# FFN gate activation, attention ScalarE step order, first layer-norm reciprocal and expert weight-split placement reworked

A Trainium2 kernel in raw Bass, reviewed for correctness before it was run.

## The reference

~~~python
import numpy as np
import jax
import jax.numpy as jnp
def _softmax(x, axis=-1):
    return jax.nn.softmax(x, axis=axis)
def _gelu(x):
    return jax.nn.gelu(x, approximate=True)
def _silu(x):
    return jax.nn.silu(x)
def _sigmoid(x):
    return jax.nn.sigmoid(x)
def _layernorm(x, axis=-1, eps=1e-05):
    m = jnp.mean(x, axis=axis, keepdims=True)
    v = jnp.var(x, axis=axis, keepdims=True)
    return (x - m) / jnp.sqrt(v + eps)
def _scatter_add(tgt, idx, src, axis=0):
    return tgt.at[idx].add(src)
def _segment_sum(src, seg, n):
    return jax.ops.segment_sum(src, seg, n)
kernel_name = 'mk_xattn_ffn_d2_seqx_r8_d77269'
def setup_inputs(seed: int=0):
    np.random.seed(seed)
    _w = jnp.asarray
    def _rec_inputs():
        import jax
        import jax.numpy as jnp
        _rk = jax.random.key(seed)
        x = -0.000125 + 0.9999 * jax.random.normal(jax.random.fold_in(_rk, 1), (2, 256, 512), jnp.float32)
        _lenS = 256 - jax.random.randint(jax.random.fold_in(_rk, 7), (2,), 0, max(1, 256 // 4) + 1, jnp.int32)
        _lenS2 = 512 - jax.random.randint(jax.random.fold_in(_rk, 8), (2,), 0, max(1, 512 // 4) + 1, jnp.int32)
        _ctx_4096P = jax.random.normal(jax.random.fold_in(_rk, 11), (2, 16, 512), jnp.float32)
        _ctx_4096c = jax.random.dirichlet(jax.random.fold_in(_rk, 511), 0.3 * jnp.ones((16,), jnp.float32), (2, 512))
        _ctx_4096t = jnp.einsum('bsk,bkd->bsd', _ctx_4096c, _ctx_4096P)
        _ctx_4096t = _ctx_4096t * jax.lax.rsqrt(jnp.mean(jnp.square(_ctx_4096t)) + 1e-12) * 0.953939
        ctx_4096 = -5.72187e-05 + 0.999849 * (_ctx_4096t + 0.3 * jax.random.normal(jax.random.fold_in(_rk, 611), (2, 512, 512), jnp.float32))
        _validS = jnp.arange(256)[None, :] < _lenS[:, None]
        _validS2 = jnp.arange(512)[None, :] < _lenS2[:, None]
        _causal = jnp.tril(jnp.ones((256, 256), dtype=bool))
        mask_1x1xSxS2_ff0 = jnp.where(jnp.ones((1, 1, 256, 512), dtype=bool), 0.0, -1000000000.0).astype(jnp.float32)
        return (x, ctx_4096, mask_1x1xSxS2_ff0)
    x, ctx_4096, mask_1x1xSxS2_ff0 = _rec_inputs()
    def _L0_xattn_setup():
        import jax, jax.numpy as jnp
        import numpy as np
        QMIN = 0.0
        QMAX = 255.0
        def fake_quant(x, scale, zp):
            s = scale.reshape(())
            z = zp.reshape(())
            q = jnp.clip(jnp.round(x / s + z), QMIN, QMAX)
            return (q - z) * s
        key = jax.random.key(seed)
        k1, k2 = jax.random.split(key)
        B, M, K, N = (4, 256, 512, 512)
        x1 = jax.random.normal(k1, (B, M, K), dtype=jnp.float32)
        x2 = jax.random.normal(k2, (B, K, N), dtype=jnp.float32)
        x1_scale = jnp.full((1,), 8.0 / 255.0, dtype=jnp.float32)
        x1_zp = jnp.full((1,), 128.0, dtype=jnp.float32)
        x2_scale = jnp.full((1,), 8.0 / 255.0, dtype=jnp.float32)
        x2_zp = jnp.full((1,), 128.0, dtype=jnp.float32)
        return {'x1': x1, 'x2': x2, 'x1_scale': x1_scale, 'x1_zp': x1_zp, 'x2_scale': x2_scale, 'x2_zp': x2_zp}
    _L0_xattn_all = _L0_xattn_setup()
    _L0_xattn_in = {k: v for k, v in _L0_xattn_all.items() if k in ('x1_scale', 'x1_zp', 'x2_scale', 'x2_zp')}
    del _L0_xattn_all
    def _L0_ffn_setup():
        import jax, jax.numpy as jnp
        import numpy as np
        GROUP = 64
        def dequant_q40(w, s, out_features, in_features):
            msb = w >> 4
            lsb = (w & 15 ^ 8) - 8
            g = jnp.concatenate([msb, lsb], axis=1).reshape(-1, GROUP)
            deq = g.astype(s.dtype) * s[:, None]
            return deq.reshape(out_features, in_features)
        key = jax.random.key(seed)
        ks = jax.random.split(key, 7)
        dim, hidden = (512, 1376)
        B, S = (2, 256)
        def packed(k, din, dout):
            return jax.random.randint(k, (din * dout // GROUP // 2, GROUP), -128, 128, dtype=jnp.int32)
        def scales(k, din, dout):
            return (jax.random.uniform(k, (din * dout // GROUP,), dtype=jnp.float32) + 0.5) * 0.01
        x = jax.random.normal(ks[0], (B, S, dim), dtype=jnp.float32)
        w1 = packed(ks[1], dim, hidden)
        s1 = scales(ks[2], dim, hidden)
        w2 = packed(ks[3], hidden, dim)
        s2 = scales(ks[4], hidden, dim)
        w3 = packed(ks[5], dim, hidden)
        s3 = scales(ks[6], dim, hidden)
        return {'x': x, 'w1': w1, 's1': s1, 'w2': w2, 's2': s2, 'w3': w3, 's3': s3}
    _L0_ffn_all = _L0_ffn_setup()
    _L0_ffn_in = {k: v for k, v in _L0_ffn_all.items() if k in ('w1', 's1', 'w2', 's2', 'w3', 's3')}
    del _L0_ffn_all
    def _L1_xattn_setup():
        import jax, jax.numpy as jnp
        import numpy as np
        NUM_HEADS = 32
        NUM_KV_HEADS = 8
        HEAD_DIM = 128
        HIDDEN = 512
        EPS = 1e-05
        def rmsnorm(x, w, eps=EPS):
            xf = x.astype(jnp.float32)
            var = jnp.mean(xf * xf, axis=-1, keepdims=True)
            return w * (xf * jax.lax.rsqrt(var + eps)).astype(x.dtype)
        key = jax.random.key(seed)
        ks = jax.random.split(key, 10)
        B, Q, KV = (1, 128, 6404)
        s = 1.0 / np.sqrt(HIDDEN)
        return {'hidden_states': jax.random.normal(ks[0], (B, Q, HIDDEN), jnp.float32), 'cross_attention_states': jax.random.normal(ks[1], (B, KV, HIDDEN), jnp.float32), 'attention_mask': jnp.zeros((B, 1, Q, KV), jnp.float32), 'q_proj_w': jax.random.normal(ks[2], (NUM_HEADS * HEAD_DIM, HIDDEN), jnp.float32) * s, 'k_proj_w': jax.random.normal(ks[3], (NUM_KV_HEADS * HEAD_DIM, HIDDEN), jnp.float32) * s, 'v_proj_w': jax.random.normal(ks[4], (NUM_KV_HEADS * HEAD_DIM, HIDDEN), jnp.float32) * s, 'o_proj_w': jax.random.normal(ks[5], (HIDDEN, NUM_HEADS * HEAD_DIM), jnp.float32) * s, 'q_norm_w': jnp.ones((HEAD_DIM,), jnp.float32), 'k_norm_w': jnp.ones((HEAD_DIM,), jnp.float32)}
    _L1_xattn_all = _L1_xattn_setup()
    _L1_xattn_in = {k: v for k, v in _L1_xattn_all.items() if k in ('q_proj_w', 'k_proj_w', 'v_proj_w', 'o_proj_w', 'q_norm_w', 'k_norm_w')}
    del _L1_xattn_all
    def _L1_ffn_setup():
        import jax, jax.numpy as jnp
        import numpy as np
        NUM_EXPERTS = 8
        D_IN = 512
        D_OUT = 512
        key = jax.random.key(seed)
        k_x, k_gw, k_gb, k_ew, k_eb = jax.random.split(key, 5)
        x = jax.random.normal(k_x, (4, 256, D_IN), dtype=jnp.float32)
        gate_w = jax.random.normal(k_gw, (NUM_EXPERTS, D_IN), dtype=jnp.float32) * 0.02
        gate_b = jax.random.normal(k_gb, (NUM_EXPERTS,), dtype=jnp.float32) * 0.02
        expert_w = jax.random.normal(k_ew, (NUM_EXPERTS, D_OUT, D_IN), dtype=jnp.float32) * 0.02
        expert_b = jax.random.normal(k_eb, (NUM_EXPERTS, D_OUT), dtype=jnp.float32) * 0.02
        return {'x': x, 'gate_w': gate_w, 'gate_b': gate_b, 'expert_w': expert_w, 'expert_b': expert_b}
    _L1_ffn_all = _L1_ffn_setup()
    _L1_ffn_in = {k: v for k, v in _L1_ffn_all.items() if k in ('gate_w', 'gate_b', 'expert_w', 'expert_b')}
    del _L1_ffn_all
    return {'x': x, 'ctx_4096': ctx_4096, 'mask_1x1xSxS2_ff0': mask_1x1xSxS2_ff0, 'L0_xattn_x1_scale': _L0_xattn_in['x1_scale'], 'L0_xattn_x1_zp': _L0_xattn_in['x1_zp'], 'L0_xattn_x2_scale': _L0_xattn_in['x2_scale'], 'L0_xattn_x2_zp': _L0_xattn_in['x2_zp'], 'L0_ffn_w1': _L0_ffn_in['w1'], 'L0_ffn_s1': _L0_ffn_in['s1'], 'L0_ffn_w2': _L0_ffn_in['w2'], 'L0_ffn_s2': _L0_ffn_in['s2'], 'L0_ffn_w3': _L0_ffn_in['w3'], 'L0_ffn_s3': _L0_ffn_in['s3'], 'L1_xattn_q_proj_w': _L1_xattn_in['q_proj_w'], 'L1_xattn_k_proj_w': _L1_xattn_in['k_proj_w'], 'L1_xattn_v_proj_w': _L1_xattn_in['v_proj_w'], 'L1_xattn_o_proj_w': _L1_xattn_in['o_proj_w'], 'L1_xattn_q_norm_w': _L1_xattn_in['q_norm_w'], 'L1_xattn_k_norm_w': _L1_xattn_in['k_norm_w'], 'L1_ffn_gate_w': _L1_ffn_in['gate_w'], 'L1_ffn_gate_b': _L1_ffn_in['gate_b'], 'L1_ffn_expert_w': _L1_ffn_in['expert_w'], 'L1_ffn_expert_b': _L1_ffn_in['expert_b']}
def reference(x, ctx_4096, mask_1x1xSxS2_ff0, L0_xattn_x1_scale, L0_xattn_x1_zp, L0_xattn_x2_scale, L0_xattn_x2_zp, L0_ffn_w1, L0_ffn_s1, L0_ffn_w2, L0_ffn_s2, L0_ffn_w3, L0_ffn_s3, L1_xattn_q_proj_w, L1_xattn_k_proj_w, L1_xattn_v_proj_w, L1_xattn_o_proj_w, L1_xattn_q_norm_w, L1_xattn_k_norm_w, L1_ffn_gate_w, L1_ffn_gate_b, L1_ffn_expert_w, L1_ffn_expert_b):
    import jax
    import jax.numpy as jnp
    def _L0_xattn_ref(x1, x2, x1_scale, x1_zp, x2_scale, x2_zp):
        import jax, jax.numpy as jnp
        import numpy as np
        QMIN = 0.0
        QMAX = 255.0
        def fake_quant(x, scale, zp):
            s = scale.reshape(())
            z = zp.reshape(())
            q = jnp.clip(jnp.round(x / s + z), QMIN, QMAX)
            return (q - z) * s
        q1 = fake_quant(x1, x1_scale, x1_zp)
        q2 = fake_quant(x2, x2_scale, x2_zp)
        return jnp.matmul(q1, q2)
    def _L0_ffn_ref(x, w1, s1, w2, s2, w3, s3):
        import jax, jax.numpy as jnp
        import numpy as np
        GROUP = 64
        def dequant_q40(w, s, out_features, in_features):
            msb = w >> 4
            lsb = (w & 15 ^ 8) - 8
            g = jnp.concatenate([msb, lsb], axis=1).reshape(-1, GROUP)
            deq = g.astype(s.dtype) * s[:, None]
            return deq.reshape(out_features, in_features)
        dim = x.shape[-1]
        hidden = w1.shape[0] * w1.shape[1] * 2 // dim
        W1 = dequant_q40(w1, s1, hidden, dim)
        W3 = dequant_q40(w3, s3, hidden, dim)
        W2 = dequant_q40(w2, s2, dim, hidden)
        a = jnp.einsum('bsd,hd->bsh', x, W1)
        b = jnp.einsum('bsd,hd->bsh', x, W3)
        h = jax.nn.silu(a) * b
        return jnp.einsum('bsh,dh->bsd', h, W2)
    def _L1_xattn_ref(hidden_states, cross_attention_states, attention_mask, q_proj_w, k_proj_w, v_proj_w, o_proj_w, q_norm_w, k_norm_w):
        import jax, jax.numpy as jnp
        import numpy as np
        NUM_HEADS = 32
        NUM_KV_HEADS = 8
        HEAD_DIM = 128
        HIDDEN = 512
        EPS = 1e-05
        def rmsnorm(x, w, eps=EPS):
            xf = x.astype(jnp.float32)
            var = jnp.mean(xf * xf, axis=-1, keepdims=True)
            return w * (xf * jax.lax.rsqrt(var + eps)).astype(x.dtype)
        B, Q, _ = hidden_states.shape
        KV = cross_attention_states.shape[1]
        n_rep = NUM_HEADS // NUM_KV_HEADS
        q = (hidden_states @ q_proj_w.T).reshape(B, Q, NUM_HEADS, HEAD_DIM).transpose(0, 2, 1, 3)
        k = (cross_attention_states @ k_proj_w.T).reshape(B, KV, NUM_KV_HEADS, HEAD_DIM).transpose(0, 2, 1, 3)
        v = (cross_attention_states @ v_proj_w.T).reshape(B, KV, NUM_KV_HEADS, HEAD_DIM).transpose(0, 2, 1, 3)
        q = rmsnorm(q, q_norm_w)
        k = jnp.repeat(k, n_rep, axis=1)
        v = jnp.repeat(v, n_rep, axis=1)
        k = rmsnorm(k, k_norm_w)
        scale = 1.0 / np.sqrt(HEAD_DIM)
        scores = jnp.einsum('bhqd,bhkd->bhqk', q, k) * scale + attention_mask
        attn = jax.nn.softmax(scores.astype(jnp.float32), axis=-1).astype(q.dtype)
        out = jnp.einsum('bhqk,bhkd->bhqd', attn, v)
        out = out.transpose(0, 2, 1, 3).reshape(B, Q, NUM_HEADS * HEAD_DIM)
        return out @ o_proj_w.T
    def _L1_ffn_ref(x, gate_w, gate_b, expert_w, expert_b):
        import jax, jax.numpy as jnp
        import numpy as np
        NUM_EXPERTS = 8
        D_IN = 512
        D_OUT = 512
        orig_shape = x.shape
        xf = x.reshape(-1, x.shape[-1])
        gate_logits = xf @ gate_w.T + gate_b
        gates = jax.nn.softmax(gate_logits, axis=-1)
        selected = jnp.argmax(gates, axis=-1)
        out = jnp.zeros((xf.shape[0], expert_w.shape[1]), dtype=xf.dtype)
        for j in range(expert_w.shape[0]):
            yj = xf @ expert_w[j].T + expert_b[j]
            out = out + jnp.where((selected == j)[:, None], yj, 0.0)
        return out.reshape(*orig_shape[:-1], expert_w.shape[1])
    x = x + _L0_xattn_ref(_layernorm(x, axis=-1), ctx_4096, L0_xattn_x1_scale, L0_xattn_x1_zp, L0_xattn_x2_scale, L0_xattn_x2_zp)
    x = x + _L0_ffn_ref(_layernorm(x, axis=-1), L0_ffn_w1, L0_ffn_s1, L0_ffn_w2, L0_ffn_s2, L0_ffn_w3, L0_ffn_s3)
    x = x + _L1_xattn_ref(_layernorm(x, axis=-1), ctx_4096, mask_1x1xSxS2_ff0, L1_xattn_q_proj_w, L1_xattn_k_proj_w, L1_xattn_v_proj_w, L1_xattn_o_proj_w, L1_xattn_q_norm_w, L1_xattn_k_norm_w)
    x = x + _L1_ffn_ref(_layernorm(x, axis=-1), L1_ffn_gate_w, L1_ffn_gate_b, L1_ffn_expert_w, L1_ffn_expert_b)
    return x
_drawn_inputs = setup_inputs
def setup_inputs(seed=0):
    import zlib
    import numpy as np
    out = dict(_drawn_inputs(seed))
    spreads = {'L1_xattn_q_norm_w': (1.0, 0.6), 'L1_xattn_k_norm_w': (1.0, 0.6)}
    factors = {'L0_ffn_s1': 2.94,
     'L0_ffn_s2': 3.051,
     'L0_ffn_s3': 3.096,
     'L1_ffn_gate_b': 64.0,
     'L1_ffn_expert_b': 64.0,
     'L1_ffn_gate_w': 5.921,
     'L1_ffn_expert_w': 5.704}
    for name, (base, spread) in spreads.items():
        noise = np.random.default_rng([zlib.crc32(name.encode()), seed]).standard_normal(out[name].shape)
        drawn = base * np.exp(spread * noise) if base else spread * noise
        out[name] = jnp.asarray(drawn.astype(out[name].dtype))
    for name, factor in factors.items():
        out[name] = (out[name] * factor).astype(out[name].dtype)
    return out
~~~

## The kernel before

This version passed the check below.

Parts that the change does not touch are left out, as marked.

~~~python
from contextlib import ExitStack
import concourse.bass as bass
from concourse import mybir
ALU = mybir.AluOpType
ACT = mybir.ActivationFunctionType
AX = mybir.AxisListType
F32 = mybir.dt.float32
F16 = mybir.dt.float16
BF16 = mybir.dt.bfloat16
I32 = mybir.dt.int32
P = 128
B, S, S2, D = 2, 256, 512, 512
T = B * S // P
C = D // P
KT = S2 // P
HEADS, KV, HD = 32, 8, 128
REP = HEADS // KV
G = KV * B
QT = S // P
GROUP = 64
HIDDEN = 1376
HT = -(-HIDDEN // P)
EXPERTS = 8
EPS = 1e-5
W_SCALE = 64.0
P_SCALE = 1024.0
O_SCALE = 16.0
ROUND = 12582912.0
MID = 128.0
BIG = 3.0e38
CTX_T, WK, NAT, WV, WQ, WO, WE = [0, 2], [1, 3], [4, 5], [6, 7], 8, 16, 24
ITEMS = 32
ITEM = 2048
CUT_V, CUT_Q, CUT_O, CUT_E = 4, 6, 14, 22
FFN_INT, FFN_SC = 1024, 1536
def kernel_program(nc, x_in, stream, ffn_int, ffn_scale, mask_in, small_in, shift_in, ident_in, bias_in, out):
    with ExitStack() as ctx:
        def sem(name):
            return ctx.enter_context(nc.semaphore(name))
        arena = ctx.enter_context(nc.sbuf_tensor("arena", [P, 204 * 256], F32))
# ... lines 41 to 90 left out
        def sb(name, shape, dtype):
            return ctx.enter_context(nc.sbuf_tensor(name, shape, dtype))
# ... lines 93 to 119 left out
        bank = [ctx.enter_context(nc.psum_tensor(f"bank{i}", [P, 512], F32)) for i in range(8)]
# ... lines 121 to 133 left out
        ln_std = sem("ln_std")
        ln_rstd = sem("ln_rstd")
        xn_ready = sem("xn_ready")
        xT_turned = sem("xT_turned")
# ... lines 138 to 147 left out
        cross_used = sem("cross_used")
        n_proj = sem("n_proj")
        n_square = sem("n_square")
        n_sumsq = sem("n_sumsq")
        n_rms = sem("n_rms")
        n_inv = sem("n_inv")
        n_unit = sem("n_unit")
        n_turned = sem("n_turned")
        n_hi = sem("n_hi")
        n_lo = sem("n_lo")
        v_proj = sem("v_proj")
        v_cut_hi = sem("v_cut_hi")
        v_cut_lo = sem("v_cut_lo")
        nibbles = sem("nibbles")
        floated = sem("floated")
        w_scaled = sem("w_scaled")
        w13_cut_hi = sem("w13_cut_hi")
        w13_cut_lo = sem("w13_cut_lo")
        w2_cut_hi = sem("w2_cut_hi")
        w2_cut_lo = sem("w2_cut_lo")
        ab_done = sem("ab_done")
        exp_a = sem("exp_a")
        silu_step = sem("silu_step")
        h_ready = sem("h_ready")
        h_cut_hi = sem("h_cut_hi")
        h_cut_lo = sem("h_cut_lo")
        ffn_tile = sem("ffn_tile")
        ffn_out = sem("ffn_out")
        scored = sem("scored")
        masked = sem("masked")
        exped = sem("exped")
        inverted = sem("inverted")
        p_ready = sem("p_ready")
        p_turned = sem("p_turned")
        p_hi = sem("p_hi")
        p_lo = sem("p_lo")
        pv_done = sem("pv_done")
        o_hi = sem("o_hi")
        o_lo = sem("o_lo")
        o_group = sem("o_group")
        o_out = sem("o_out")
        logits = sem("logits")
        chosen = sem("chosen")
        choice_turned = sem("choice_turned")
# ... lines 192 to 196 left out
        def wait(eng, s, count):
            if not (isinstance(count, int) and count <= 0):
                eng.wait_ge(s, count)
        def item_of(cut):
# ... lines 201 to 203 left out
        def cut_target(cut, par):
# ... lines 205 to 209 left out
            return chunks(wv_hi[:, cut - CUT_V, :]), chunks(wv_lo[:, cut - CUT_V, :])
        def k_units(eng, step, after_first=None, after_third=None):
            for half in range(2):
                step(half, 0, 0)
# ... lines 214 to 228 left out
        def _(sp):
# ... lines 230 to 273 left out
            for t in range(T):
                sp.wait_ge(e_added, T * (EXPERTS - 1) + t + 1)
                sp.dma_start(out[t * P:(t + 1) * P, :], x_res[:, t, :]).then_inc(out_stored, 16)
            sp.wait_ge(out_stored, 16 * T)
        @block.gpsimd
        def _(pool):
            steps = [0]
            def then(ins):
                steps[0] += 1
                ins.then_inc(pool_step, 1)
                pool.wait_ge(pool_step, steps[0])
            pool.wait_ge(cst_ready, 1)
            pool.wait_ge(ln_rstd, 1)
            for t in range(T):
                then(nc.gpsimd.tensor_scalar(xn[:, t, :], x_res[:, t, :], ln_mv[:, t, 0:1], ln_r[:, t:t + 1],
                                             ALU.subtract, ALU.mult))
                then(nc.gpsimd.tensor_scalar(xn[:, t, :], xn[:, t, :], cst[:, 0:1], small[:, 1:2],
                                             ALU.mult, ALU.add))
                nc.gpsimd.tensor_scalar(xn[:, t, :], xn[:, t, :], 255.0, 0.0, ALU.min, ALU.max).then_inc(x_scaled, 1)
            for b in range(B):
                pool.wait_ge(ring_in[NAT[b] % 2], 16 * (NAT[b] // 2 + 1))
# ... lines 295 to 318 left out
        def _(act):
            def cut(c, par, target, scale):
                r = item_of(c) if isinstance(c, int) else c + 2
                act.wait_ge(ring_in[par], (r // 2 + 1) * 16 if isinstance(r, int) else 8 * (r - par) + 16)
                nc.scalar.activation(target, chunks(ring[:, par, :]), ACT.Copy, scale=scale).then_inc(cut_hi, 1)
            def layer_norm_std(stage, t0, t1):
                act.wait_ge(ln_stats, T * stage + t1)
                nc.scalar.activation(ln_sd[:, t0:t1], ln_mv[:, t0:t1, 1], ACT.Sqrt, bias=eps[:]).then_inc(ln_std, 1)
            def turned_x(stage):
                for t in range(T):
                    act.wait_ge(xT_turned, T * (stage - 1) + t + 1)
                    nc.scalar.activation(xT_hi[:, :, t * P:(t + 1) * P],
                                         bank[4 + t][:].rearrange("p (c n) -> p c n", c=C),
                                         ACT.Copy).then_inc(xT_cut_hi, 1)
            def norm_square(n, par, square):
                act.wait_ge(n_proj, n + 1)
                wait(act, n_sumsq, n - 1)
                nc.scalar.activation(square[:, par, :], bank[par][:], ACT.Square,
                                     scale=1.0 / W_SCALE).then_inc(n_square, 1)
                act.wait_ge(n_sumsq, n + 1)
                nc.scalar.activation(rms[:, par, :], sumsq[:, par, :], ACT.Sqrt, bias=eps[:],
                                     scale=1.0 / HD).then_inc(n_rms, 1)
            def norm_hi(n, par, target, weight):
                act.wait_ge(n_turned, n + 1)
                nc.scalar.activation(target, bank[2 + par][:].rearrange("p (h n) -> p h n", h=REP), ACT.Copy,
                                     scale=weight).then_inc(n_hi, 1)
            act.wait_ge(cst_ready, 1)
            layer_norm_std(0, 0, T)
# ... lines 347 to 363 left out
            act.wait_ge(const_in, 48)
            nc.scalar.activation(gate_hi[:], small[:, 24:56], ACT.Copy, scale=W_SCALE).then_inc(cst_ready, 1)
            for t in range(T):
                layer_norm_std(1, t, t + 1)
            def v_step(half, i, par):
                act.wait_ge(v_proj, 8 * half + i + 1)
                nc.scalar.activation(v_hi[:, REP * half:REP * half + REP, bass.ds(i * P, P)],
                                     bank[par][:].rearrange("p (h n) -> p h n", h=REP), ACT.Copy,
                                     scale=1.0 / W_SCALE).then_inc(v_cut_hi, 1)
            def to_float(j, par):
                act.wait_ge(nibbles, j + 1)
                wait(act, w13_cut_lo, j)
                nc.scalar.activation(w13_f, nib[:, 0:1024], ACT.Copy)
                wait(act, w2_cut_lo, j - 1)
                nc.scalar.activation(w2_f[par], nib[:, 1024:1536], ACT.Copy).then_inc(floated, 1)
            def w13_hi_part(j, par):
                act.wait_ge(w_scaled, j + 1)
                wait(act, ab_done, j - 1)
                nc.scalar.activation(w13_hi[par], w13_f, ACT.Copy, scale=W_SCALE).then_inc(w13_cut_hi, 1)
            def w2_hi_part(j, par):
                act.wait_ge(w_scaled, j + 1)
                wait(act, ffn_tile, j - 1)
                nc.scalar.activation(w2_hi[par], w2_f[par], ACT.Copy, scale=W_SCALE).then_inc(w2_cut_hi, 1)
            with act.Fori(0, 4) as m:
                v_step(0, 2 * m, 0)
                v_step(0, 2 * m + 1, 1)
            turned_x(1)
            to_float(0, 0)
            with act.Fori(0, 3) as m:
                v_step(1, 2 * m, 0)
                v_step(1, 2 * m + 1, 1)
            w13_hi_part(0, 0)
            w2_hi_part(0, 0)
            v_step(1, 6, 0)
            to_float(1, 1)
            v_step(1, 7, 1)
            w13_hi_part(1, 1)
            def ffn_step(j, par):
                if not (isinstance(j, int) and j + 2 >= HT):
                    to_float(j + 2, par)
                act.wait_ge(ab_done, j + 1)
                wait(act, h_ready, j)
                nc.scalar.activation(xn[:, 0, :], bank[2 * par][:], ACT.Exp, scale=-1.0 / W_SCALE).then_inc(exp_a, 1)
                act.wait_ge(h_ready, j + 1)
                wait(act, ffn_tile, j - 1)
                nc.scalar.activation(h_hi[par], xn[:, 3, :], ACT.Copy).then_inc(h_cut_hi, 1)
                if not (isinstance(j, int) and j + 2 >= HT):
                    w13_hi_part(j + 2, par)
                if not (isinstance(j, int) and j + 1 >= HT):
                    w2_hi_part(j + 1, 1 - par)
            ffn_step(0, 0)
            ffn_step(1, 1)
            with act.Fori(1, 4) as m:
                ffn_step(2 * m, 0)
                ffn_step(2 * m + 1, 1)
            for j in range(8, HT):
                ffn_step(j, j % 2)
            def q_cut(kv, par):
                wait(act, n_proj, 16 + 4 * kv - 4)
                cut(CUT_Q + kv, par, chunks(wq_hi[par]), W_SCALE)
            def q_target(flat, kv, t):
                base = kv * (B * REP * S) + (t // QT) * (REP * S)
                return flat[:, bass.ds(base, REP * S)].rearrange("p (h n) -> p h n", h=REP)[
                    :, :, (t % QT) * P:(t % QT + 1) * P]
            def q_tail(kv, t):
                norm_hi(16 + 4 * kv + t, t % 2, q_target(q_hi, kv, t), cst[:, 10:11])
            def q_group(kv, par):
                for t in range(T):
                    norm_square(16 + 4 * kv + t, t % 2, xn[:, 2:4, :])
                    if t:
                        q_tail(kv, t - 1)
                    elif not (isinstance(kv, int) and kv == 0):
                        q_tail(kv - 1, T - 1)
                    if t == 1 and not (isinstance(kv, int) and kv + 1 >= KV):
                        q_cut(kv + 1, 1 - par)
            for t in range(T):
                layer_norm_std(2, t, t + 1)
            q_cut(0, 0)
            turned_x(2)
            q_group(0, 0)
            q_group(1, 1)
            with act.Fori(1, 3) as m:
                q_group(2 * m, 0)
                q_group(2 * m + 1, 1)
            q_group(6, 0)
            q_group(7, 1)
            q_tail(7, T - 1)
            def o_hi_part(m, pair):
                act.wait_ge(pv_done, m + 1)
                nc.scalar.activation(q_hi[:, bass.ds(m * 512, 512)], bank[6 + pair][:], ACT.Copy,
                                     scale=O_SCALE / P_SCALE).then_inc(o_hi, 1)
            def attend(g, u):
                k = 8 * g + u
                first, last = isinstance(g, int) and g == 0, isinstance(g, int) and g == G
                if u == 0 and not (isinstance(g, int) and g < 2):
                    o_hi_part(2 * g - 3, 1)
                if u == 4 and not first:
                    o_hi_part(2 * g - 2, 0)
                if not last:
                    act.wait_ge(masked, k + 1)
                    nc.scalar.activation(xn[:, u % 4, :], xn[:, u % 4, :], ACT.Exp, bias=nmax[:, u % 4:u % 4 + 1],
                                         scale=-1.0, accum_out=psum_p[:, u % 4:u % 4 + 1]).then_inc(exped, 1)
                if not (first and u < 3) and not (last and u >= 3):
                    w = (u + 5) % 8
                    act.wait_ge(p_turned, k - 2)
                    if u >= 3:
                        wait(act, pv_done, 2 * g + w // 4 - 1)
                    else:
                        wait(act, pv_done, 2 * g - 2)
                    pair, h, qt = w // 4, w // 2 % 2, w % 2
                    nc.scalar.activation(pT_hi[pair][:, :, h * S + qt * P:h * S + (qt + 1) * P],
                                         bank[4 + w % 2][:].rearrange("p (k n) -> p k n", k=KT),
                                         ACT.Copy, scale=P_SCALE).then_inc(p_hi, 1)
            for u in range(8):
                attend(0, u)
            for u in range(8):
                attend(1, u)
            with act.Fori(2, G) as g:
                for u in range(8):
                    attend(g, u)
            for u in range(8):
                attend(G, u)
            o_hi_part(2 * G - 1, 1)
            def o_cut(kv, par):
                wait(act, o_group, kv - 1)
                cut(CUT_O + kv, par, chunks(wo_hi[par]), W_SCALE)
            def e_cut(j, par):
                wait(act, e_unit, T * (j - 1))
                cut(CUT_E + j, par, chunks(wq_hi[par]), W_SCALE)
            o_cut(0, 0)
            o_cut(1, 1)
            with act.Fori(1, KV // 2) as m:
                o_cut(2 * m, 0)
                o_cut(2 * m + 1, 1)
            e_cut(0, 0)
            e_cut(1, 1)
            for t in range(T):
                layer_norm_std(3, t, t + 1)
            turned_x(3)
            with act.Fori(1, EXPERTS // 2) as m:
                e_cut(2 * m, 0)
                e_cut(2 * m + 1, 1)
        @block.vector
        def _(dve):
            steps = [0]
            def then(ins):
                steps[0] += 1
                ins.then_inc(dve_step, 1)
                dve.wait_ge(dve_step, steps[0])
            def cut(c, par, hi, lo, scale):
                dve.wait_ge(cut_hi, c + 1)
                nc.vector.scalar_tensor_tensor(lo, chunks(ring[:, par, :]), scale, hi, ALU.mult,
                                               ALU.subtract).then_inc(cut_lo, 1)
            def cut_k(c):
                hi, lo = cut_target(c, 0)
                cut(c, item_of(c) % 2, hi, lo, 1.0 if c in (0, 2) else W_SCALE)
            def layer_norm_stats(t):
                then(nc.vector.bn_stats(ln_st[:, t, :], x_res[:, t, :]))
                nc.vector.bn_aggr(ln_mv[:, t, :], ln_st[:, t, :]).then_inc(ln_stats, 1)
            def layer_norm_out(stage, t):
                dve.wait_ge(ln_std, 1 + T * (stage - 1) + t + 1)
                then(nc.vector.reciprocal(ln_r[:, t:t + 1], ln_sd[:, t:t + 1]))
                nc.vector.tensor_scalar(xn[:, t, :], x_res[:, t, :], ln_mv[:, t, 0:1], ln_r[:, t:t + 1],
                                        ALU.subtract, ALU.mult).then_inc(xn_ready, 1)
            def turned_x(stage):
                for t in range(T):
                    dve.wait_ge(xT_cut_hi, T * (stage - 1) + t + 1)
                    nc.vector.tensor_tensor(xT_lo[:, :, t * P:(t + 1) * P],
                                            bank[4 + t][:].rearrange("p (c n) -> p c n", c=C),
                                            xT_hi[:, :, t * P:(t + 1) * P], ALU.subtract).then_inc(xT_cut_lo, 1)
            def norm_scale(n, par, square, unit):
                dve.wait_ge(n_square, n + 1)
                nc.vector.tensor_reduce(sumsq[:, par, :], square[:, par, :].rearrange("p (h n) -> p h n", h=REP),
                                        AX.X, ALU.add).then_inc(n_sumsq, 1)
                dve.wait_ge(n_rms, n + 1)
                nc.vector.reciprocal(inv_rms[:, par, :], rms[:, par, :]).then_inc(n_inv, 1)
                dve.wait_ge(n_inv, n + 1)
                wait(dve, n_turned, n - 1)
# ... lines 542 to 546 left out
            def norm_lo(n, par, hi, lo, weight):
                dve.wait_ge(n_hi, n + 1)
                nc.vector.scalar_tensor_tensor(lo, bank[2 + par][:].rearrange("p (h n) -> p h n", h=REP), weight,
                                               hi, ALU.mult, ALU.subtract).then_inc(n_lo, 1)
            nc.vector.memset(ones_b[:], 1.0)
            nc.vector.memset(eps[:], EPS)
            dve.wait_ge(const_in, 48)
            nc.vector.tensor_copy(ident_b[:], ident[:])
            then(nc.vector.reciprocal(cst[:, 0:1], small[:, 0:1]))
            nc.vector.reciprocal(cst[:, 1:2], small[:, 2:3])
            nc.vector.tensor_tensor(cst[:, 2:3], small[:, 0:1], small[:, 2:3], ALU.mult)
            nc.vector.tensor_scalar(cst[:, 3:4], small[:, 1:2], -1.0, MID, ALU.mult, ALU.add)
            then(nc.vector.tensor_scalar(cst[:, 4:5], small[:, 3:4], -1.0, MID, ALU.mult, ALU.add))
            then(nc.vector.tensor_tensor(cst[:, 5:6], cst[:, 3:4], cst[:, 4:5], ALU.mult))
            then(nc.vector.tensor_scalar(cst[:, 5:6], cst[:, 5:6], float(S2), None, ALU.mult))
            nc.vector.tensor_scalar(cst[:, 10:12], small[:, 4:6], float(HD) ** -0.25, None,
                                    ALU.mult).then_inc(cst_ready, 1)
            dve.wait_ge(x_loaded, 16)
            for t in range(T):
                layer_norm_stats(t)
            dve.wait_ge(ln_std, 1)
            nc.vector.reciprocal(ln_r[:], ln_sd[:]).then_inc(ln_rstd, 1)
            cut_k(0)
            cut_k(1)
            def k_tail(half, i, par):
                hs = slice(REP * half, REP * half + REP)
                norm_lo(8 * half + i, par, kT_hi[:, hs, bass.ds(i * P, P)], kT_lo[:, hs, bass.ds(i * P, P)],
                        cst[:, 11:12])
            def k_step(half, i, par):
                norm_scale(8 * half + i, par, k_square, k_unit)
                if isinstance(i, int) and i == 0:
                    if half:
                        quantise()
                        k_tail(half - 1, 7, 1)
                else:
                    k_tail(half, i - 1, 1 - par)
            def quantise():
                for t in range(T):
                    dve.wait_ge(x_scaled, t + 1)
                    then(nc.vector.tensor_scalar(q1[:, t, :], xn[:, t, :], ROUND, ROUND + MID, ALU.add,
                                                 ALU.subtract))
                    nc.vector.tensor_reduce(row_sum[:, t:t + 1], q1[:, t, :], AX.X, ALU.add).then_inc(q1_ready, 1)
                for b in range(B):
                    dve.wait_ge(nat_scaled, b + 1)
                    nc.vector.tensor_scalar(q2[:, b, :, :], chunks(ring[:, NAT[b] % 2, :]), ROUND, ROUND + MID,
                                            ALU.add, ALU.subtract).then_inc(q2_ready, 1)
            k_units(dve, k_step, lambda: cut_k(2), lambda: cut_k(3))
            k_tail(1, 7, 1)
# ... lines 595 to 599 left out
            cut_k(4)
            then(nc.vector.tensor_scalar(row_term[:], row_sum[:], cst[:, 4:5], cst[:, 5:6], ALU.mult, ALU.add))
            for b in range(B):
                dve.wait_ge(col_sum, b + 1)
                then(nc.vector.tensor_scalar(col_term[:, b, :], bank[4 + b][:], cst[:, 3:4], None, ALU.mult))
            for t in range(T + 1):
                if t < T:
# ... lines 607 to 618 left out
            def v_step(half, i, par):
                hs = slice(REP * half, REP * half + REP)
                dve.wait_ge(v_cut_hi, 8 * half + i + 1)
                nc.vector.scalar_tensor_tensor(v_lo[:, hs, bass.ds(i * P, P)],
                                               bank[par][:].rearrange("p (h n) -> p h n", h=REP), 1.0 / W_SCALE,
                                               v_hi[:, hs, bass.ds(i * P, P)], ALU.mult,
                                               ALU.subtract).then_inc(v_cut_lo, 1)
            def unpack(j, par):
                dve.wait_ge(ffn_in[par], 16 * (j + 2 - par))
# ... lines 628 to 639 left out
            def w13_lo_part(j, par):
                dve.wait_ge(w13_cut_hi, j + 1)
                nc.vector.scalar_tensor_tensor(w13_lo[par], w13_f, W_SCALE, w13_hi[par], ALU.mult,
                                               ALU.subtract).then_inc(w13_cut_lo, 1)
            def w2_lo_part(j, par):
                dve.wait_ge(w2_cut_hi, j + 1)
                nc.vector.scalar_tensor_tensor(w2_lo[par], w2_f[par], W_SCALE, w2_hi[par], ALU.mult,
                                               ALU.subtract).then_inc(w2_cut_lo, 1)
            with dve.Fori(0, 4) as m:
                v_step(0, 2 * m, 0)
                v_step(0, 2 * m + 1, 1)
            turned_x(1)
            unpack(0, 0)
            with dve.Fori(0, 3) as m:
                v_step(1, 2 * m, 0)
                v_step(1, 2 * m + 1, 1)
            w13_lo_part(0, 0)
            w2_lo_part(0, 0)
            unpack(1, 1)
            v_step(1, 6, 0)
            v_step(1, 7, 1)
            w13_lo_part(1, 1)
            def ffn_step(j, par):
                if not (isinstance(j, int) and j + 2 >= HT):
                    unpack(j + 2, par)
                dve.wait_ge(exp_a, j + 1)
                wait(dve, silu_step, 3 * j)
                nc.vector.tensor_scalar(xn[:, 0, :], xn[:, 0, :], 1.0, None, ALU.add).then_inc(silu_step, 1)
                dve.wait_ge(silu_step, 3 * j + 1)
                nc.vector.reciprocal(xn[:, 1, :], xn[:, 0, :]).then_inc(silu_step, 1)
                dve.wait_ge(silu_step, 3 * j + 2)
                nc.vector.tensor_tensor(xn[:, 2, :], bank[2 * par][:], xn[:, 1, :], ALU.mult).then_inc(silu_step, 1)
                dve.wait_ge(silu_step, 3 * j + 3)
                wait(dve, h_cut_lo, j)
                nc.vector.scalar_tensor_tensor(xn[:, 3, :], xn[:, 2, :], W_SCALE ** -2, bank[2 * par + 1][:],
                                               ALU.mult, ALU.mult).then_inc(h_ready, 1)
                dve.wait_ge(h_cut_hi, j + 1)
                nc.vector.tensor_tensor(h_lo[par], xn[:, 3, :], h_hi[par], ALU.subtract).then_inc(h_cut_lo, 1)
                if not (isinstance(j, int) and j + 2 >= HT):
                    w13_lo_part(j + 2, par)
                if not (isinstance(j, int) and j + 1 >= HT):
                    w2_lo_part(j + 1, 1 - par)
            ffn_step(0, 0)
            ffn_step(1, 1)
            with dve.Fori(1, 4) as m:
                ffn_step(2 * m, 0)
                ffn_step(2 * m + 1, 1)
            for j in range(8, HT):
                ffn_step(j, j % 2)
            def residual(stage, done, per, banks, scale):
                for t in range(T + 1):
                    if t < T:
                        dve.wait_ge(done, per + t)
                        then(nc.vector.scalar_tensor_tensor(x_res[:, t, :], banks[t][:], scale, x_res[:, t, :],
                                                            ALU.mult, ALU.add))
                        layer_norm_stats(t)
                    if t:
                        layer_norm_out(stage, t - 1)
            residual(2, ffn_out, 1, bank[4:8], 1.0 / W_SCALE)
# ... lines 699 to 706 left out
            def q_group(kv, par):
                for t in range(T):
                    norm_scale(16 + 4 * kv + t, t % 2, xn[:, 2:4, :], xn[:, 0:2, :])
                    if t:
                        q_tail(kv, t - 1)
                    elif not (isinstance(kv, int) and kv == 0):
                        q_tail(kv - 1, T - 1)
                    if t == 1 and not (isinstance(kv, int) and kv + 1 >= KV):
                        q_cut(kv + 1, 1 - par)
            q_cut(0, 0)
# ... lines 717 to 725 left out
            def o_lo_part(m, pair):
                dve.wait_ge(o_hi, m + 1)
                nc.vector.scalar_tensor_tensor(q_lo[:, bass.ds(m * 512, 512)], bank[6 + pair][:],
                                               O_SCALE / P_SCALE, q_hi[:, bass.ds(m * 512, 512)], ALU.mult,
                                               ALU.subtract).then_inc(o_lo, 1)
            def attend(g, u):
                k = 8 * g + u
# ... lines 733 to 737 left out
                if not (first and u < 2) and not (last and u > 1):
                    wait(dve, exped, k - 1)
                if not last:
                    dve.wait_ge(scored, k + 1)
# ... lines 742 to 744 left out
                if not (first and u < 2) and not (last and u > 1):
                    v = (u + 2) % 4
                    nc.vector.reciprocal(inv_p[:, v:v + 1], psum_p[:, v:v + 1]).then_inc(inverted, 1)
                if not last:
                    nc.vector.tensor_tensor_reduce(xn[:, u % 4, :], bank[u % 4][:], mask[:, u % 2, :], -1.0, BIG,
                                                   ALU.add, ALU.min, nmax[:, u % 4:u % 4 + 1]).then_inc(masked, 1)
                if not (first and u < 3) and not (last and u >= 3):
                    w = (u + 5) % 8
# ... lines 753 to 755 left out
                    nc.vector.scalar_tensor_tensor(pT_lo[pair][:, :, cols],
                                                   bank[4 + w % 2][:].rearrange("p (k n) -> p k n", k=KT), P_SCALE,
                                                   pT_hi[pair][:, :, cols], ALU.mult,
                                                   ALU.subtract).then_inc(p_lo, 1)
            for u in range(8):
                attend(0, u)
# ... lines 762 to 769 left out
            def o_cut(kv, par):
                cut(CUT_O + kv, par, chunks(wo_hi[par]), chunks(wo_lo[par]), W_SCALE)
            def e_cut(j, par):
                cut(CUT_E + j, par, chunks(wq_hi[par]), chunks(wq_lo[par]), W_SCALE)
            with dve.Fori(0, KV // 2) as m:
                o_cut(2 * m, 0)
                o_cut(2 * m + 1, 1)
            e_cut(0, 0)
            e_cut(1, 1)
            dve.wait_ge(cst_ready, 2)
            then(nc.vector.scalar_tensor_tensor(gate_lo[:], small[:, 24:56], W_SCALE, gate_hi[:], ALU.mult,
                                                ALU.subtract))
            residual(3, o_out, 1, bank[0:4], 1.0 / (W_SCALE * O_SCALE))
            turned_x(3)
            gate_bias, index = small[:, 8:16], small[:, 16:24]
            for t in range(T):
                dve.wait_ge(logits, T)
                then(nc.vector.scalar_tensor_tensor(lg[:, t, :], bank[0][:, t * EXPERTS:(t + 1) * EXPERTS],
                                                    1.0 / W_SCALE, gate_bias, ALU.mult, ALU.add))
            then(nc.vector.tensor_reduce(top[:], lg[:], AX.X, ALU.max))
            for t in range(T):
                then(nc.vector.tensor_scalar(cand[:, t, :], lg[:, t, :], top[:, t:t + 1], float(EXPERTS),
                                             ALU.is_lt, ALU.mult))
                then(nc.vector.tensor_tensor(cand[:, t, :], cand[:, t, :], index, ALU.add))
            then(nc.vector.tensor_reduce(first[:], cand[:], AX.X, ALU.min))
            for t in range(T):
                then(nc.vector.tensor_scalar(onehot[:, t, :], index, first[:, t:t + 1], None, ALU.is_equal))
                nc.vector.tensor_scalar(onehot_s[:, t, :], onehot[:, t, :], 1.0 / W_SCALE, None,
                                        ALU.mult).then_inc(chosen, 1)
            bias_hl = [wo_hi[0][0:EXPERTS, 0:D], wo_lo[0][0:EXPERTS, 0:D]]
            dve.wait_ge(bias_loaded, 16)
            then(nc.vector.tensor_scalar(bias_hl[0], bias_f[:], W_SCALE, None, ALU.mult))
            then(nc.vector.scalar_tensor_tensor(bias_hl[1], bias_f[:], W_SCALE, bias_hl[0], ALU.mult, ALU.subtract))
            dve.wait_ge(choice_turned, 1)
            nc.vector.tensor_copy(oneT, bank[1][0:EXPERTS, :].rearrange("e (t n) -> e t n", t=T)).then_inc(
                choice_T, 1)
            for t in range(T):
                dve.wait_ge(bias_out, t + 1)
                nc.vector.scalar_tensor_tensor(x_res[:, t, :], bank[2 + t % 2][:], 1.0 / W_SCALE,
                                               x_res[:, t, :], ALU.mult, ALU.add).then_inc(bias_added, 1)
            dve.wait_ge(bias_added, T)
            def expert(j):
                for t in range(T):
                    dve.wait_ge(e_unit, T * j + t + 1)
                    wait(dve, e_added, T * (j - 1) + t + 1)
                    nc.vector.scalar_tensor_tensor(x_res[:, t, :], bank[4 + t][:], onehot_s[:, t, bass.ds(j, 1)],
                                                   x_res[:, t, :], ALU.mult, ALU.add).then_inc(e_added, 1)
            expert(0)
            expert(1)
            with dve.Fori(1, EXPERTS // 2) as m:
                e_cut(2 * m, 0)
                expert(2 * m)
                e_cut(2 * m + 1, 1)
                expert(2 * m + 1)
        @block.tensor
        def _(pe):
            def three(out_ap, pairs, start=True, stop=True):
                n = 0
                for (w_hi, w_lo), (m_hi, m_lo) in pairs:
                    for w, m in ((w_hi, m_hi), (w_hi, m_lo), (w_lo, m_hi)):
                        mm = nc.tensor.matmul(out_ap, w, m, start=start and n == 0,
                                              stop=stop and n == 3 * len(pairs) - 1, skip_group_check=True)
                        n += 1
                return mm
            def turn_x(stage):
                for t in range(T):
                    pe.wait_ge(xn_ready, T * (stage - 1) + t + 1)
                    for c in range(C):
                        mm = nc.tensor.transpose(bank[4 + t][:, c * P:(c + 1) * P], xn[:, t, c * P:(c + 1) * P],
                                                 ident[:])
                    mm.then_inc(xT_turned, 1)
            def norm_turn(n, par, unit):
                pe.wait_ge(n_unit, n + 1)
                wait(pe, n_lo, n - 1)
                for h in range(REP):
# ... lines 845 to 852 left out
            def k_step(half, i, par):
# ... lines 854 to 857 left out
                kv_project(i, par, half, wk_hi, wk_lo).then_inc(n_proj, 1)
                if not (isinstance(n, int) and n == 0):
                    norm_turn(n - 1, 1 - par, k_unit)
            pe.wait_ge(const_in, 48)
            k_units(pe, k_step, None, lambda: pe.wait_ge(cut_lo, 3))
            norm_turn(15, 1, k_unit)
            for t in range(T):
# ... lines 865 to 899 left out
            def ffn_ab(j, par):
                pe.wait_ge(w13_cut_lo, j + 1)
                wait(pe, h_ready, j - 1)
                for mat in range(2):
                    mm = three(bank[2 * par + mat][:],
# ... lines 905 to 908 left out
            def ffn_down(j, par, start=False, stop=False):
                pe.wait_ge(h_cut_lo, j + 1)
                pe.wait_ge(w2_cut_lo, j + 1)
                for t in range(T):
# ... lines 913 to 953 left out
            def attend(g, u):
                k = 8 * g + u
                first, last = isinstance(g, int) and g == 0, isinstance(g, int) and g == G
                if not last:
                    wait(pe, masked, k - 3)
                    h, qt = u // 2, u % 2
                    off = g * (REP * S) + h * S + qt * P
# ... lines 961 to 991 left out
            def o_step(kv, par, start=False, stop=False):
# ... lines 993 to 1002 left out
                if not stop:
                    mm.then_inc(o_group, 1)
            pe.wait_ge(masked, 8 * G)
            pe.wait_ge(o_lo, 2 * G)
            o_step(0, 0, start=True)
# ... lines 1008 to 1014 left out
            for t in range(T):
                pe.wait_ge(xT_cut_lo, 3 * T + t + 1 - T)
                tok = slice(t * P, (t + 1) * P)
                three(bank[0][:, t * EXPERTS:(t + 1) * EXPERTS],
                      [((xT_hi[:, c, tok], xT_lo[:, c, tok]),
                        (gate_hi[:, c * EXPERTS:(c + 1) * EXPERTS], gate_lo[:, c * EXPERTS:(c + 1) * EXPERTS]))
                       for c in range(C)]).then_inc(logits, 1)
            def expert(j, par):
                pe.wait_ge(cut_lo, CUT_E + j + 1)
                for t in range(T):
# ... lines 1025 to 1050 left out
def kernel(**inputs):
# ... lines 1052 to 1096 left out
    args = [nc.dram_tensor(f"in_{k}", v.shape, mb.dt.from_np(v.dtype), kind="ExternalInput").ap()
            for k, v in arrays.items()]
    out = nc.dram_tensor("out", (B * S, D), mb.dt.float32, kind="ExternalOutput").ap()
# ... lines 1100 to 1103 left out
~~~

## The change

The FFN gate now comes from one ScalarE `Silu` activation instead of an exponential followed by an add, a reciprocal and a product on VectorE. Its intermediate and the product `h` alternate between two slots of `xn` by parity. In attention, ScalarE evacuates the transposed probabilities of an earlier unit before it takes the exponential of the current one, so that VectorE and TensorE get their operand sooner. The first layer norm refines its reciprocal standard deviation with one Newton step, because that value feeds a rounding quantiser. In the expert loop, VectorE splits the next expert's weights after the first token tile of the current expert, so that TensorE finds them ready.

~~~diff
--- before.py
+++ after.py
@@ -165,10 +165,9 @@
         w13_cut_lo = sem("w13_cut_lo")
         w2_cut_hi = sem("w2_cut_hi")
         w2_cut_lo = sem("w2_cut_lo")
         ab_done = sem("ab_done")
-        exp_a = sem("exp_a")
-        silu_step = sem("silu_step")
+        silu_a = sem("silu_a")
         h_ready = sem("h_ready")
         h_cut_hi = sem("h_cut_hi")
         h_cut_lo = sem("h_cut_lo")
         ffn_tile = sem("ffn_tile")
@@ -401,13 +400,13 @@
             def ffn_step(j, par):
                 if not (isinstance(j, int) and j + 2 >= HT):
                     to_float(j + 2, par)
                 act.wait_ge(ab_done, j + 1)
-                wait(act, h_ready, j)
-                nc.scalar.activation(xn[:, 0, :], bank[2 * par][:], ACT.Exp, scale=-1.0 / W_SCALE).then_inc(exp_a, 1)
+                wait(act, h_ready, j - 1)
+                nc.scalar.activation(xn[:, par, :], bank[2 * par][:], ACT.Silu, scale=1.0 / W_SCALE).then_inc(silu_a, 1)
                 act.wait_ge(h_ready, j + 1)
                 wait(act, ffn_tile, j - 1)
-                nc.scalar.activation(h_hi[par], xn[:, 3, :], ACT.Copy).then_inc(h_cut_hi, 1)
+                nc.scalar.activation(h_hi[par], xn[:, 2 + par, :], ACT.Copy).then_inc(h_cut_hi, 1)
                 if not (isinstance(j, int) and j + 2 >= HT):
                     w13_hi_part(j + 2, par)
                 if not (isinstance(j, int) and j + 1 >= HT):
                     w2_hi_part(j + 1, 1 - par)
@@ -458,12 +457,8 @@
                 if u == 0 and not (isinstance(g, int) and g < 2):
                     o_hi_part(2 * g - 3, 1)
                 if u == 4 and not first:
                     o_hi_part(2 * g - 2, 0)
-                if not last:
-                    act.wait_ge(masked, k + 1)
-                    nc.scalar.activation(xn[:, u % 4, :], xn[:, u % 4, :], ACT.Exp, bias=nmax[:, u % 4:u % 4 + 1],
-                                         scale=-1.0, accum_out=psum_p[:, u % 4:u % 4 + 1]).then_inc(exped, 1)
                 if not (first and u < 3) and not (last and u >= 3):
                     w = (u + 5) % 8
                     act.wait_ge(p_turned, k - 2)
                     if u >= 3:
@@ -473,8 +468,12 @@
                     pair, h, qt = w // 4, w // 2 % 2, w % 2
                     nc.scalar.activation(pT_hi[pair][:, :, h * S + qt * P:h * S + (qt + 1) * P],
                                          bank[4 + w % 2][:].rearrange("p (k n) -> p k n", k=KT),
                                          ACT.Copy, scale=P_SCALE).then_inc(p_hi, 1)
+                if not last:
+                    act.wait_ge(masked, k + 1)
+                    nc.scalar.activation(xn[:, u % 4, :], xn[:, u % 4, :], ACT.Exp, bias=nmax[:, u % 4:u % 4 + 1],
+                                         scale=-1.0, accum_out=psum_p[:, u % 4:u % 4 + 1]).then_inc(exped, 1)
             for u in range(8):
                 attend(0, u)
             for u in range(8):
                 attend(1, u)
@@ -564,9 +563,13 @@
             dve.wait_ge(x_loaded, 16)
             for t in range(T):
                 layer_norm_stats(t)
             dve.wait_ge(ln_std, 1)
-            nc.vector.reciprocal(ln_r[:], ln_sd[:]).then_inc(ln_rstd, 1)
+            then(nc.vector.reciprocal(ln_r[:], ln_sd[:]))
+            then(nc.vector.tensor_tensor(first[:], ln_r[:], ln_r[:], ALU.mult))
+            then(nc.vector.scalar_tensor_tensor(first[:], ln_mv[:, :, 1], eps[:], first[:], ALU.add, ALU.mult))
+            then(nc.vector.tensor_scalar(first[:], first[:], -0.5, 1.5, ALU.mult, ALU.add))
+            nc.vector.tensor_tensor(ln_r[:], ln_r[:], first[:], ALU.mult).then_inc(ln_rstd, 1)
             cut_k(0)
             cut_k(1)
             def k_tail(half, i, par):
                 hs = slice(REP * half, REP * half + REP)
@@ -661,21 +664,14 @@
             w13_lo_part(1, 1)
             def ffn_step(j, par):
                 if not (isinstance(j, int) and j + 2 >= HT):
                     unpack(j + 2, par)
-                dve.wait_ge(exp_a, j + 1)
-                wait(dve, silu_step, 3 * j)
-                nc.vector.tensor_scalar(xn[:, 0, :], xn[:, 0, :], 1.0, None, ALU.add).then_inc(silu_step, 1)
-                dve.wait_ge(silu_step, 3 * j + 1)
-                nc.vector.reciprocal(xn[:, 1, :], xn[:, 0, :]).then_inc(silu_step, 1)
-                dve.wait_ge(silu_step, 3 * j + 2)
-                nc.vector.tensor_tensor(xn[:, 2, :], bank[2 * par][:], xn[:, 1, :], ALU.mult).then_inc(silu_step, 1)
-                dve.wait_ge(silu_step, 3 * j + 3)
-                wait(dve, h_cut_lo, j)
-                nc.vector.scalar_tensor_tensor(xn[:, 3, :], xn[:, 2, :], W_SCALE ** -2, bank[2 * par + 1][:],
-                                               ALU.mult, ALU.mult).then_inc(h_ready, 1)
+                dve.wait_ge(silu_a, j + 1)
+                wait(dve, h_cut_lo, j - 1)
+                nc.vector.scalar_tensor_tensor(xn[:, 2 + par, :], xn[:, par, :], 1.0 / W_SCALE,
+                                               bank[2 * par + 1][:], ALU.mult, ALU.mult).then_inc(h_ready, 1)
                 dve.wait_ge(h_cut_hi, j + 1)
-                nc.vector.tensor_tensor(h_lo[par], xn[:, 3, :], h_hi[par], ALU.subtract).then_inc(h_cut_lo, 1)
+                nc.vector.tensor_tensor(h_lo[par], xn[:, 2 + par, :], h_hi[par], ALU.subtract).then_inc(h_cut_lo, 1)
                 if not (isinstance(j, int) and j + 2 >= HT):
                     w13_lo_part(j + 2, par)
                 if not (isinstance(j, int) and j + 1 >= HT):
                     w2_lo_part(j + 1, 1 - par)
@@ -807,21 +803,21 @@
                 dve.wait_ge(bias_out, t + 1)
                 nc.vector.scalar_tensor_tensor(x_res[:, t, :], bank[2 + t % 2][:], 1.0 / W_SCALE,
                                                x_res[:, t, :], ALU.mult, ALU.add).then_inc(bias_added, 1)
             dve.wait_ge(bias_added, T)
-            def expert(j):
+            def expert(j, following=None):
                 for t in range(T):
+                    if t == 1 and following is not None:
+                        e_cut(*following)
                     dve.wait_ge(e_unit, T * j + t + 1)
                     wait(dve, e_added, T * (j - 1) + t + 1)
                     nc.vector.scalar_tensor_tensor(x_res[:, t, :], bank[4 + t][:], onehot_s[:, t, bass.ds(j, 1)],
                                                    x_res[:, t, :], ALU.mult, ALU.add).then_inc(e_added, 1)
             expert(0)
-            expert(1)
             with dve.Fori(1, EXPERTS // 2) as m:
-                e_cut(2 * m, 0)
-                expert(2 * m)
-                e_cut(2 * m + 1, 1)
-                expert(2 * m + 1)
+                expert(2 * m - 1, (2 * m, 0))
+                expert(2 * m, (2 * m + 1, 1))
+            expert(EXPERTS - 1)
         @block.tensor
         def _(pe):
             def three(out_ap, pairs, start=True, stop=True):
                 n = 0
~~~

## The check

The check is the build for the chip, then a run in the instruction-level simulator with its race detector on. The run must end, and the outputs must be finite and agree with the reference within bounds. The ways it can end:

A. it passes
B. a data race: two accesses to the same memory (SBUF, PSUM or DRAM) that nothing orders, a PSUM bank conflict among them
C. a semaphore race: a wait that different increments can meet, or an increment or clear that is not ordered with a wait and can change what the wait sees
D. deadlock or hang: instructions wait on each other for ever, whether the build finds the cycle, the simulator stops, or the run times out
E. NaN or inf turns up in an output or on the way
F. wrong values: finite, but they differ from the reference by more than the check allows
G. a read of memory that was never written or still holds another tile's data, or an access out of bounds
H. the build refuses the kernel: no space, an operand or instruction that the hardware rules do not allow, or a check of the builder such as low-precision accumulation
I. the chip stops the program with an error

## The review, before the run

**FFN, riskiest for buffers.** ScalarE writes `xn[:, par, :]`, and VectorE reads it after `dve.wait_ge(silu_a, j + 1)`. The slot is rewritten two steps later behind `wait(act, h_ready, j - 1)`, which covers the VectorE read of step j-2. For j = 0 and 1 the count is at most 0 and the wait is skipped, since the slots are fresh.

`xn[:, 2 + par, :]` is written by VectorE and read by ScalarE after `h_ready >= j + 1`. Its rewrite at j follows `h_cut_lo >= j - 1` and the `h_cut_hi >= j - 1` wait made in step j-2.

Entry to the FFN: `turned_x(1)` on both engines lies behind PE's last reads of `xn`. Exit: `residual(2, ...)` waits `ffn_out`, which lies behind every `h_cut_lo`.

Banks: `bank[2 * par]` is now read only by ScalarE and `bank[2 * par + 1]` only by VectorE. PE rewrites both for j+2 after `h_ready >= j + 1`, which implies `silu_a`, so the ScalarE read is covered. Each of `silu_a` and `h_ready` gets one increment per step, 11 in all.

Scale: bank/64 goes into Silu, then 1/64 times 64·b, so h = silu(a)·b.

**Attention order.** `copy(k-3)` now precedes `exp(k)`, so a cycle would need `copy(k-3)` to depend on `exp(k)`.
- It waits `p_turned >= k - 2`, hence normalised unit k-3. That unit needs the reciprocal that VectorE takes at step k-1 behind `exped >= k - 2`, that is `exp(k-3)`.
- `exp(k)` is consumed by the reciprocal at VectorE step k+2, which already sat behind `p_lo` of unit k-3.
- The `pv_done` waits name earlier pairs: at u = 3, pair 0 of g-1; at u = 7, pair 1 of g-1.
- First trips: units 0 to 2 run exp with no copy. At u = 3, `copy(0)` needs the reciprocal at VectorE step 2, which needs only `exp(0)`.

No visible code relies on `p_hi` to imply the newer exp; VectorE waits `exped` explicitly. `psum_p`, `nmax` and `xn` keep their guard through `masked >= k + 1`. The middle of the PE and Pool attention code is not shown, but the dependency argument does not need its exact lag.

**Newton step.** `first` receives one value per `t` from `cand`, so it is [P, T], matching `ln_r` and `ln_mv[:, :, 1]`. The formula r·(1.5 − 0.5·(v+eps)·r²) is right. Every intermediate passes through `then`, and the last product carries `ln_rstd`, which Pool waits on. `eps` was set by VectorE long before, with completed waits in between. `ln_mv` is covered through `ln_stats` and `ln_std`. The local `first, last` inside `attend` shadows the tile only inside `attend`, which does not use the tile. `first` is written before it is read, and its later use for routing is far away. If it were an arena view it could overlap live data, but its size and use suggest a small separate tensor.

**Experts.** Order is expert 0, then for m = 1..3 experts 2m-1 and 2m, then 7: all eight, once each. Cuts 2 to 7 keep their order. `e_cut(2m)` after t = 0 of expert 2m-1 needs ScalarE's `e_unit >= 4·(2m-1)`, and VectorE has already seen 4·(2m-1)+1. That wait also proves PE finished expert 2m-2, which last read `wq_lo[0]`. Expert 1 uses the cut made before the loop. Expert 3 uses the one inside expert 2. The remaining tiles t = 1..3 need no later cut, so no cycle forms. Offsets 2m-1 run 1, 3, 5, in bounds, and expressions such as `2 * g - 3` were already in use.

**Numerics.** Silu avoids the exp/reciprocal chain. The Newton step should leave rstd within a few ulp; quantiser flips stay rare. Routing near-ties are the only amplifier.

**Least trust:** `ACT.Silu`. It is a listed function, but this kernel did not use it in the code shown, so support and accuracy in the build and simulator are assumed.

A 86%, B 3%, C 1%, D 3%, E 1%, F 3%, G 1%, H 2%, I 0%.

Forecast: A.

## The result

The version passed the check.

## Which parts matter

Each of these was run through the same check:

- the change without its part at lines 462 to 477 (from `if not last:`) of the kernel before: passed the check

## Why

The version passed, and so did the same change without its part at lines 462 to 477. The attention reorder is therefore neither needed for the pass nor harmful to it. No other part was left out in a run.

**FFN slots.** At step j ScalarE writes `xn[:, par, :]`. VectorE's read from step j-2 raised `h_ready` to j-1, and `wait(act, h_ready, j - 1)` names that count. The wait is also implied: at step j-1 ScalarE already passed `act.wait_ge(h_ready, j + 1)`, which there means j. The product slot `xn[:, 2 + par, :]` has two readers at step j-2. ScalarE's read is closed by the `h_cut_hi` wait of that step, and VectorE's own by `wait(dve, h_cut_lo, j - 1)`. Putting both values back in one slot while keeping these looser waits would weaken the written guards.

**FFN banks.** `bank[2 * par]` is now read by ScalarE alone. PE names no `silu_a`; beside its wait on `w13_cut_lo` for the weights it waits on `h_ready`, in `wait(pe, h_ready, j - 1)`. That holds because VectorE raises `h_ready` only after `dve.wait_ge(silu_a, j + 1)`, which follows ScalarE's read. Without that wait, VectorE would read the `xn` slot unordered with its write.

**Scale.** The bank holds 64·a and 64·b. `scale=1.0 / W_SCALE` restores a before Silu, so only b still carries a factor of 64, and the product uses `1.0 / W_SCALE`. Keeping the old `W_SCALE ** -2` would have made h 64 times too small.

**Attention.** In step k ScalarE now runs the copy of unit k-3, then the exponential of unit k. The copy needs the reciprocal of unit k-3, which VectorE takes at step k-1 behind `exped` at k-2, a count reached by the exponential of unit k-3. VectorE uses exponential k at step k+2, in code after its own `p_lo` for unit k-3, which already needed that copy. No visible wait makes copy k-3 depend on exponential k, and the run ended, so no omitted one does. After the move `p_hi` no longer implies the newer exponential. The visible reader waits on `exped` itself, and the pass shows that no omitted line broke.

**Newton step.** Each intermediate goes through `then`, which waits for the result, and only the last product raises `ln_rstd`. The VectorE page says a same-engine read after write is not safe without a wait, so an unwrapped step could have fed stale data. The sign in `-0.5, 1.5` gives r·(1.5 − 0.5·(v+eps)·r²).

**Experts.** VectorE does expert 0, six in the loop (1 to 6) and expert 7. That is 8·4 = 32 increments of `e_added`, the highest count SP awaits. Dropping `expert(EXPERTS - 1)` would leave SP waiting for 29 for ever.

The cut for 2m sits after tile 0 of expert 2m-1. ScalarE's half waits `e_unit` at 4·(2m-1), and VectorE has by then seen one more than that. The cut for 2m+1 follows by the same count. Parities alternate 0, 1, matching the ring slots.

**Not settled.** The runs do not separate the Silu, Newton and expert parts, nor show whether the Newton step is needed beside the new Silu; the kernel before met the bounds without it. The slips named here were not run. The declaration of `first` and parts of PE's and Pool's code are left out above.

## On a chip

The pass leaves open how closely the chip's Silu table follows the true function: the ScalarE pages say an activation is a piecewise cubic built to a per-function error bound, and give no bound for Silu. It also says nothing of speed: nothing shown measures whether the reorderings help on a chip.

## The review in hindsight

The review forecast a pass and was right. The deciding steps were the transitive bank argument, "`h_ready >= j + 1`, which implies `silu_a`", and the attention check that asked whether `copy(k-3)` could depend on `exp(k)` and traced the reciprocal to VectorE step k-1. The pass of the whole change agrees with the view that the reorder is safe; the run without it shows that the other parts do not depend on it. The expert counts, worked out with m = 1..3, also hold.

Two small points. It is right that `wait(act, h_ready, j - 1)` covers the Silu slot, though ScalarE's own `act.wait_ge(h_ready, j + 1)` of the step before already gives a higher count. And it calls routing near-ties "the only amplifier" just after mentioning quantiser flips; `quantise()` rounds, so it amplifies small errors too. Neither affects the forecast. Its least-trusted place, `ACT.Silu`, turned out to build and to meet the bounds in the simulator.

## What to carry to other kernels

When a bank read moves from one engine to another, check that the semaphore the bank's writer waits on still follows the new reader, directly or through another wait. When two steps of one engine swap places, list what the later one used to imply for its waiters, and ask whether the step moved forward depends on the step moved back. When a loop is rotated, count the peeled calls and the loop trips against the last count anyone waits for.
